# A change to a kernel

A Trainium2 kernel in Tile for eight cores. Each change is traced through the code before it is run; then its result is given, and at the end why.

## The inputs

From the reference program:

~~~python
kernel_name = 'mk_sandwich_d2_jaxref_r4_d745db'
~~~

The reference program's inputs, by name, type and shape, before any split over the cores:

~~~text
L0_attn_x: bfloat16 [4, 1024, 256]
L0_attn_wq: bfloat16 [256, 256]
L0_attn_bq: bfloat16 [256]
L0_attn_wk: bfloat16 [256, 256]
L0_attn_bk: bfloat16 [256]
L0_attn_wv: bfloat16 [256, 256]
L0_attn_bv: bfloat16 [256]
L0_attn_wo: bfloat16 [256, 256]
L0_attn_bo: bfloat16 [256]
L0_ffn_sg_w: bfloat16 [512, 256]
L0_ffn_su_w: bfloat16 [512, 256]
L0_ffn_sd_w: bfloat16 [256, 512]
L0_ffn_router_w: bfloat16 [8, 256]
L0_ffn_routing_bias: bfloat16 [8]
L0_ffn_wg: bfloat16 [8, 512, 256]
L0_ffn_wu: bfloat16 [8, 512, 256]
L0_ffn_wd: bfloat16 [8, 256, 512]
L1_attn_Wq: bfloat16 [256, 256]
L1_attn_bq: bfloat16 [256]
L1_attn_Wk: bfloat16 [256, 64]
L1_attn_bk: bfloat16 [64]
L1_attn_Wv: bfloat16 [256, 64]
L1_attn_bv: bfloat16 [64]
L1_attn_Wo: bfloat16 [256, 256]
L1_attn_bo: bfloat16 [256]
L1_ffn_gate_w: bfloat16 [8, 256]
L1_ffn_W1: bfloat16 [8, 384, 256]
L1_ffn_W2: bfloat16 [8, 256, 192]
L1_ffn_Ws1: bfloat16 [768, 256]
L1_ffn_Ws2: bfloat16 [256, 384]
~~~

## The kernel

This version passes the check below.

~~~python
import concourse.bass as bass
import concourse.tile as tile
from concourse import mybir
from concourse.masks import make_identity
BF = mybir.dt.bfloat16
F32 = mybir.dt.float32
FR = mybir.dt.float32r
ALU = mybir.AluOpType
ACT = mybir.ActivationFunctionType
AX = mybir.AxisListType
RG = [list(range(8))]
SHIFT = 160.0
def input_shard_spec():
    r8 = ("core_a", "core_b", "hbm")
    r4 = ("core_a", "core_b")
    return {
        "L0_attn_x": (None, r8, None),
        "L0_ffn_wg": (r8, None, None),
        "L0_ffn_wu": (r8, None, None),
        "L0_ffn_wd": (r8, None, None),
        "L0_ffn_sg_w": (r4, "hbm"),
        "L0_ffn_su_w": (r4, "hbm"),
        "L0_ffn_sd_w": ("hbm", r4),
        "L1_ffn_W1": (r8, None, None),
        "L1_ffn_W2": (r8, None, None),
    }
def kernel(tc, ins, outs):
    nc = tc.nc
    out = outs[0]
    with tc.sbuf_pool(name="cst", bufs=1) as cst, tc.sbuf_pool(name="wk", bufs=2) as wk, tc.sbuf_pool(
        name="wk3", bufs=3
    ) as wk3, tc.sbuf_pool(name="wk8", bufs=7) as wk8, tc.psum_pool(name="psc", bufs=2) as psc, tc.psum_pool(name="pgen", bufs=2) as pgen, tc.psum_pool(
        name="pacc", bufs=1
    ) as pacc, tc.psum_pool(name="pav", bufs=1) as pav:
        def ct(shape, dt, name):
            return cst.tile(shape, dt, name=name)
        with tc.manual_schedule():
            emit(tc, nc, ins, out, cst, wk, wk3, wk8, psc, pgen, pacc, pav)
def emit(tc, nc, ins, out, cst, wk, wk3, wk8, psc, pgen, pacc, pav):
    def ct(shape, dt, name):
        return cst.tile(shape, dt, name=name)
    kp = "(k p) n -> p k n"
    DMA = nc.sync.dma_start
    x0 = ct([128, 4, 256], BF, "x0")
    wkv = ct([128, 2, 512], BF, "wkv")
    bkvr = ct([1, 512], BF, "bkvr")
    bqr = ct([1, 256], BF, "bqr")
    bor = ct([1, 256], BF, "bor")
    wq0 = ct([128, 2, 256], BF, "wq0")
    wo0 = ct([128, 2, 256], BF, "wo0")
    sgu = ct([128, 3, 128], BF, "sgu")
    wg = ct([128, 4, 256], BF, "wg")
    wu = ct([128, 4, 256], BF, "wu")
    wd = ct([128, 2, 512], BF, "wd")
    row = "(o n) -> o n"
    DMA2 = nc.scalar.dma_start
    DMA(out=x0[:, 0, :], in_=ins["L0_attn_x"][0, :, :])
    DMA2(out=x0[:, 1, :], in_=ins["L0_attn_x"][1, :, :])
    DMA(out=x0[:, 2, :], in_=ins["L0_attn_x"][2, :, :])
    DMA2(out=x0[:, 3, :], in_=ins["L0_attn_x"][3, :, :])
    DMA2(out=wkv[:, :, 0:256], in_=ins["L0_attn_wk"][:, :].rearrange(kp, p=128))
    DMA(out=wkv[:, :, 256:512], in_=ins["L0_attn_wv"][:, :].rearrange(kp, p=128))
    DMA(out=bkvr[:, 0:256], in_=ins["L0_attn_bk"][:].rearrange(row, o=1))
    DMA(out=bkvr[:, 256:512], in_=ins["L0_attn_bv"][:].rearrange(row, o=1))
    DMA(out=wg[:], in_=ins["L0_ffn_wg"][0, :, :].rearrange(kp, p=128))
    DMA(out=wu[:], in_=ins["L0_ffn_wu"][0, :, :].rearrange(kp, p=128))
    DMA(out=wd[:], in_=ins["L0_ffn_wd"][0, :, :].rearrange(kp, p=128))
    DMA(out=sgu[:, 0, :], in_=ins["L0_ffn_sg_w"][:, :])
    DMA(out=sgu[:, 1, :], in_=ins["L0_ffn_su_w"][:, :])
    DMA(out=sgu[:, 2, :], in_=ins["L0_ffn_sd_w"][:, :])
    DMA(out=wq0[:], in_=ins["L0_attn_wq"][:, :].rearrange(kp, p=128))
    DMA(out=bqr[:], in_=ins["L0_attn_bq"][:].rearrange(row, o=1))
    DMA(out=wo0[:], in_=ins["L0_attn_wo"][:, :].rearrange(kp, p=128))
    DMA(out=bor[:], in_=ins["L0_attn_bo"][:].rearrange(row, o=1))
    rw = ct([8, 256], BF, "rw")
    rb = ct([128, 8], BF, "rb")
    gw = ct([8, 256], BF, "gw")
    DMA(out=rw[:], in_=ins["L0_ffn_router_w"][:, :])
    DMA(out=rb[:], in_=ins["L0_ffn_routing_bias"][:].partition_broadcast(128))
    DMA(out=gw[:], in_=ins["L1_ffn_gate_w"][:, :])
    wq1r = ct([128, 2, 256], BF, "wq1r")
    wk1r = ct([128, 2, 64], BF, "wk1r")
    wv1 = ct([128, 2, 64], BF, "wv1")
    wo1 = ct([128, 2, 256], BF, "wo1")
    bo1 = ct([128, 256], BF, "bo1")
    bv1 = ct([128, 64], BF, "bv1")
    brq = ct([4, 4, 32], BF, "brq")
    brk = ct([1, 4, 32], BF, "brk")
    def loads1():
        DMA(out=wq1r[:], in_=ins["L1_attn_Wq"][:, :].rearrange(kp, p=128))
        DMA(out=wk1r[:], in_=ins["L1_attn_Wk"][:, :].rearrange(kp, p=128))
        DMA(out=wv1[:], in_=ins["L1_attn_Wv"][:, :].rearrange(kp, p=128))
        DMA(out=brq[:, :, 0:16], in_=ins["L1_attn_bq"][:].rearrange("(h g d) -> g h d", h=4, g=4))
        DMA(out=brk[0:1, :, 0:16], in_=ins["L1_attn_bk"][:].rearrange("(o h d) -> o h d", o=1, h=4))
        DMA(out=wo1[:], in_=ins["L1_attn_Wo"][:, :].rearrange(kp, p=128))
        DMA(out=bo1[:], in_=ins["L1_attn_bo"][:].partition_broadcast(128))
        DMA(out=bv1[:], in_=ins["L1_attn_bv"][:].partition_broadcast(128))
    nhalf = ct([128, 1], F32, "nhalf")
    nc.gpsimd.memset(nhalf[:], -0.5)
    ident = ct([128, 128], BF, "ident")
    make_identity(nc, ident[:])
    ones = ct([1, 512], BF, "ones")
    nc.vector.memset(ones[:], 1.0)
    identf = ct([128, 128], F32, "identf")
    nc.vector.tensor_copy(identf[:], ident[:])
    mask = ct([128, 8], F32, "mask")
    with nc.allow_low_precision("0/1 mask"):
        nc.vector.reduce_sum(mask[:], ident[:].rearrange("p (h e) -> p h e", e=16), axis=AX.X)
    nc.vector.memset(brq[:], 0.0)
    nc.vector.memset(brk[:], 0.0)
    nc.vector.memset(brq[:, :, 16:17], -SHIFT)
    nc.vector.memset(brk[:, :, 16:17], 1.0)
    loads1()
    wo0f = ct([128, 2, 256], FR, "wo0f")
    wq1 = ct([128, 2, 4, 4, 32], BF, "wq1")
    wk1 = ct([128, 2, 4, 32], BF, "wk1")
    def gen(dt=F32, n=512):
        return pgen.tile([128, n], dt, name="gen")
    def sct():
        return psc.tile([128, 2, 512], F32, name="sc")
    def hop(n):
        for _ in range(n):
            yield
    def transp(dst, src, np_=128):
        nc.tensor.transpose(dst, src, ident[0:np_, 0:np_])
    def copy(act, o, s):
        if act:
            nc.scalar.copy(o, s)
        else:
            nc.vector.tensor_copy(o, s)
    def stats(src):
        st = wk8.tile([128, 6], F32, name="st")
        mv = wk8.tile([128, 2], F32, name="mv")
        ve = wk8.tile([128, 1], F32, name="ve")
        rs = wk8.tile([128, 1], F32, name="rs")
        nc.vector.bn_stats(st[:], src)
        nc.vector.bn_aggr(mv[:], st[:])
        nc.gpsimd.tensor_scalar(ve[:], mv[:, 1:2], 1e-5, 1.0, ALU.add, ALU.mult)
        nc.gpsimd.tensor_tensor(rs[:], ve[:], nhalf[:], ALU.pow)
        return mv, rs
    def ln_tile(dst, src, mv, rs):
        nc.vector.tensor_scalar(dst, src, mv[:, 0:1], rs[:], ALU.subtract, ALU.mult)
    def drain(g):
        for _ in g:
            pass
    def seq(*gs):
        for g in gs:
            yield from g
    def par(main, *sides):
        acc = [0.0] * len(sides)
        live = [True] * len(sides)
        for _ in main:
            for k, (g, rate) in enumerate(sides):
                acc[k] += rate
                while live[k] and acc[k] >= 1:
                    acc[k] -= 1
                    live[k] = next(g, "end") != "end"
            yield
        gs = [g for (g, _), l in zip(sides, live) if l]
        while gs:
            gs = [g for g in gs if next(g, "end") != "end"]
            yield
    warm = gen()
    for k in range(30):
        nc.tensor.matmul(warm[:, 0:128], ident[:], ident[:], start=True, stop=True)
    xT0 = ct([128, 2, 512], BF, "xT0")
    kvc = ct([128, 4, 2, 17], F32, "kvc")
    qT0 = ct([128, 2, 512], FR, "qT0")
    ln0 = [stats(x0[:, b, :]) for b in range(4)]
    def l0_in(b):
        xn = wk3.tile([128, 256], BF, name="xn")
        ln_tile(xn[:], x0[:, b, :], *ln0[b])
        tp = gen(BF, 1024)
        for kk in range(2):
            transp(tp[:, kk * 128 : kk * 128 + 128], xn[:, kk * 128 : kk * 128 + 128])
        copy(
            b % 2,
            xT0[:, :, b * 128 : b * 128 + 128],
            tp[:, 0:256].rearrange("p (k t) -> p k t", k=2),
        )
    def l0_kv(p):
        ps = sct()
        for i in range(2):
            b = 2 * p + i
            for kk in range(2):
                nc.tensor.matmul(
                    ps[:, i, :], xT0[:, kk, b * 128 : b * 128 + 128], wkv[:, kk, :], start=kk == 0, stop=False
                )
            nc.tensor.matmul(ps[:, i, :], ones[:, 0:128], bkvr[:], start=False, stop=True)
        kf = wk.tile([128, 2, 256], BF, name="ct")
        vf = wk.tile([128, 2, 2, 129], BF, name="kve")
        mn = wk.tile([128, 2, 256], F32, name="wb")
        ex = wk.tile([128, 2, 256], F32, name="wb1")
        nc.gpsimd.memset(vf[:, :, :, 128:129], 1.0)
        nc.scalar.activation(mn[:], ps[:, :, 0:256], ACT.Relu, scale=-1.0)
        nc.scalar.activation(ex[:], mn[:], ACT.Exp, scale=-1.0)
        nc.scalar.copy(vf[:, :, :, 0:128], ps[:, :, 256:512].rearrange("p b (j n) -> p b j n", j=2))
        nc.vector.scalar_tensor_tensor(kf[:], ps[:, :, 0:256], 0.0, ex[:], ALU.max, ALU.add)
        return kf, vf
    def l0_state(b, kf, vf):
        ps = gen()
        for j in range(2):
            nc.tensor.matmul(
                ps[:, j * 129 : j * 129 + 129],
                kf[:, b % 2, j * 128 : j * 128 + 128],
                vf[:, b % 2, j, :],
                start=j == 0,
                stop=True,
                skip_group_check=True,
            )
        tm = wk.tile([128, 2, 8, 16], F32, name="tm")
        p3 = ps[:, 0:258].rearrange("p (j n) -> p j n", j=2)
        nc.vector.tensor_tensor(
            tm[:],
            p3[:, :, 0:128].rearrange("p j (h e) -> p j h e", e=16),
            mask[:].unsqueeze(1).unsqueeze(3).to_broadcast([128, 2, 8, 16]),
            ALU.mult,
        )
        nc.vector.reduce_sum(kvc[:, b, :, 0:16], tm[:].rearrange("p j h e -> p j e h"), axis=AX.X)
        nc.vector.tensor_copy(kvc[:, b, :, 16], p3[:, :, 128])
    mym = [ct([128, n], BF, "mym%d" % i) for i, n in enumerate((1152, 768, 1536))]
    evm = [ct([128, 8, n], BF, "evm%d" % i) for i, n in enumerate((1152, 768, 1536))]
    mysh, evsh = mym[0][:, 0:384], evm[0][:, :, 0:384]
    myw = [mym[0][:, 384:1152], mym[1][:], mym[2][:, 0:768], mym[2][:, 768:1536]]
    evw = [evm[0][:, :, 384:1152], evm[1][:], evm[2][:, :, 0:768], evm[2][:, :, 768:1536]]
    myl = ct([128, 1280], BF, "myl")
    def w0_share():
        ps = pacc.tile([128, 1024], BF, name="acc")
        for k, a in enumerate((0, 2, 1)):
            transp(ps[:, k * 128 : k * 128 + 128], sgu[:, a, :])
        nc.scalar.copy(mysh[:, 0:256], ps[:, 0:256])
        nc.scalar.mul(mysh[:, 256:384], ps[:, 256:384], 0.5)
    def w0_expert(i):
        ps = (pav if i % 2 == 0 else pacc).tile([128, 1024], BF, name="av" if i % 2 == 0 else "acc")
        for kk in range(2):
            ks = slice(kk * 128, kk * 128 + 128)
            transp(ps[:, kk * 128 : kk * 128 + 128], wg[:, i, ks])
            transp(ps[:, 256 + kk * 128 : 384 + kk * 128], wu[:, i, ks])
            transp(ps[:, 512 + kk * 128 : 640 + kk * 128], wd[:, kk, i * 128 : i * 128 + 128])
        copy(i % 2 == 0, myw[i], ps[:, 0:768])
    def l0_q(j):
        ps = gen()
        js = slice(j * 128, j * 128 + 128)
        for kk in range(2):
            nc.tensor.matmul(ps[:], wq0[:, kk, js], xT0[:, kk, :], start=kk == 0, stop=False)
        nc.tensor.matmul(ps[:], bqr[:, js], ones[:], start=False, stop=True)
        mq = wk.tile([128, 512], F32, name="wb")
        eq = wk.tile([128, 512], F32, name="wb1")
        nc.scalar.activation(mq[:], ps[:], ACT.Relu, scale=-1.0)
        nc.scalar.activation(eq[:], mq[:], ACT.Exp, scale=-1.0)
        nc.vector.scalar_tensor_tensor(qT0[:, j, :], ps[:], 0.0, eq[:], ALU.max, ALU.add)
    l0_in(0)
    l0_in(1)
    l0_in(2)
    l0_in(3)
    kv0 = l0_kv(0)
    kv1 = l0_kv(1)
    w0_expert(0)
    w0_share()
    l0_state(0, *kv0)
    l0_state(1, *kv0)
    w0_expert(1)
    l0_state(2, *kv1)
    l0_state(3, *kv1)
    w0_expert(2)
    w0_expert(3)
    kva = ct([128, 8, 136], F32, "evl")
    dsts = [kva] + evm
    srcs = [kvc[:].rearrange("p b j e -> p (b j e)")] + [m[:] for m in mym]
    with tc.collective(replica_groups=RG, shared_outs=[e[:] for e in dsts], sems=4) as cc:
        incs = [
            cc.remote_dma_broadcast_einops(d[:], m, remote_sem=cc.sems[k], repeat="R p f -> S p R f")
            for k, (d, m) in enumerate(zip(dsts, srcs))
        ]
        for k, d in enumerate(dsts):
            cc.wait_inc(cc.sems[k], incs[k], acquire=[d[:]])
    def gather(dst, src):
        with tc.collective(replica_groups=RG, shared_outs=[dst[:]], sems=1) as cc:
            (rsem,) = cc.sems
            inc = cc.remote_dma_broadcast_einops(dst[:], src[:], remote_sem=rsem, repeat="R p f -> S p R f")
            cc.wait_inc(rsem, inc, acquire=[dst[:]])
    l0_q(0)
    l0_q(1)
    rwT = ct([128, 2, 8], F32, "rwT")
    gwT = ct([128, 2, 8], F32, "gwT")
    ps = gen(BF, 1024)
    for kk in range(2):
        ks = slice(kk * 128, kk * 128 + 128)
        transp(ps[:, kk * 8 : kk * 8 + 8], rw[:, ks], 8)
        transp(ps[:, 16 + kk * 8 : 24 + kk * 8], gw[:, ks], 8)
    nc.scalar.copy(rwT[:].rearrange("p k e -> p (k e)"), ps[:, 0:16])
    nc.scalar.copy(gwT[:].rearrange("p k e -> p (k e)"), ps[:, 16:32])
    nc.scalar.copy(wo0f[:], wo0[:])
    xr = ct([128, 4, 256], F32, "xr")
    xT = ct([128, 2, 512], BF, "xT")
    def chain(b, src, xin, rT, lg_of, act, lag):
        mv1, rs1 = stats(src)
        yield from hop(lag)
        t = wk.tile([128, 256], F32, name="ct")
        nmr = wk8.tile([128, 1], F32, name="nmr")
        nc.vector.scalar_tensor_tensor(t[:], src, rs1[:], xin, ALU.mult, ALU.add)
        nc.vector.scalar_tensor_tensor(nmr[:], mv1[:, 0:1], -1.0, rs1[:], ALU.mult, ALU.mult)
        mv2, rs2 = stats(t[:])
        nc.gpsimd.tensor_scalar(xr[:, b, :], t[:], 1.0, nmr[:], ALU.mult, ALU.add)
        yield from hop(lag)
        bt = slice(b * 128, b * 128 + 128)
        if rT is None:
            xf = wk.tile([128, 256], BF, name="xfb")
            ln_tile(xf[:], t[:], mv2, rs2)
            yield from hop(lag)
            ps = gen(BF, 1024)
            for kk in range(2):
                transp(ps[:, kk * 128 : kk * 128 + 128], xf[:, kk * 128 : kk * 128 + 128])
            copy(act, xT[:, :, bt], ps[:, 0:256].rearrange("p (k t) -> p k t", k=2))
            yield from hop(lag)
            return
        xf = wk.tile([128, 256], F32, name="xf")
        ln_tile(xf[:], t[:], mv2, rs2)
        yield from hop(lag)
        ps = gen()
        for kk in range(2):
            nc.tensor.transpose(ps[:, kk * 128 : kk * 128 + 128], xf[:, kk * 128 : kk * 128 + 128], identf[:])
        xTf = wk.tile([128, 2, 128], F32, name="tm")
        nc.vector.tensor_copy(xTf[:], ps[:, 0:256].rearrange("p (k t) -> p k t", k=2))
        if act:
            nc.scalar.copy(xT[:, :, bt], ps[:, 0:256].rearrange("p (k t) -> p k t", k=2))
        else:
            nc.gpsimd.tensor_copy(xT[:, :, bt], xTf[:])
        yield from hop(lag)
        ps = gen()
        for kk in range(2):
            nc.tensor.matmul(ps[:, 0:8], xTf[:, kk, :], rT[:, kk, :], start=kk == 0, stop=kk == 1)
        yield from lg_of(b, ps[:, 0:8])
    xw, wbs = {}, {}
    wts0 = [ct([128, 8], BF, "wts%d" % b) for b in range(4)]
    def bcast_w(dst, lhs, act):
        n = len(lhs)
        for q in range(0, n, 4):
            m = min(4, n - q)
            ps = gen()
            for k in range(m):
                nc.tensor.matmul(
                    ps[:, k * 128 : k * 128 + 128], lhs[q + k], ident[:], start=k == 0, stop=True, skip_group_check=True
                )
            copy(act, dst[:, q : q + m, :].rearrange("p e t -> p (e t)"), ps[:, 0 : m * 128])
            yield
    def small(n, dt=F32):
        return wk8.tile([128, 8], dt, name=n)
    def route0(act, lag=1):
        def f(b, lp):
            lg, th, pr, pm, m8 = small("lg"), small("th8"), small("pr"), small("pm"), small("m8")
            sm = wk8.tile([128, 1], F32, name="sm")
            wts = wts0[b]
            nc.vector.tensor_tensor(lg[:], lp, rb[:], ALU.add)
            nc.scalar.activation(th[:], lg[:], ACT.Tanh, scale=0.5)
            nc.vector.max(m8[:], lg[:])
            yield from hop(lag)
            nc.vector.tensor_scalar(pr[:], th[:], 1.0, None, ALU.add)
            nc.vector.scalar_tensor_tensor(pm[:], lg[:], m8[:, 1:2], pr[:], ALU.is_ge, ALU.mult)
            nc.vector.reduce_sum(sm[:], pm[:], axis=AX.X)
            nc.vector.reciprocal(sm[:], sm[:])
            nc.vector.tensor_scalar(wts[:], pm[:], sm[:], 0.5, ALU.mult, ALU.mult)
            yield
        return f
    def scale_x(b, act):
        wb = wk.tile([128, 8, 128], BF, name="wb")
        yield from bcast_w(wb, [wts0[b][:, e : e + 1].to_broadcast([128, 128]) for e in range(8)], act)
        xw[b] = wk.tile([128, 8, 2, 128], BF, name="xw")
        for e in range(8):
            nc.gpsimd.tensor_tensor(
                xw[b][:, e, :, :],
                xT[:, :, b * 128 : b * 128 + 128],
                wb[:, e : e + 1, :].to_broadcast([128, 2, 128]),
                ALU.mult,
            )
            if e % 2:
                yield
    def route1(act, lag):
        def f(b, lp):
            lg, pr, pm, m8, nm = small("lg"), small("pr"), small("pm"), small("m8"), small("th8")
            sm = wk8.tile([128, 1], F32, name="sm")
            wts = small("wts", BF)
            nc.vector.tensor_copy(lg[:], lp)
            nc.vector.max(m8[:], lg[:])
            nc.vector.tensor_scalar(nm[:], lg[:], m8[:, 0:1], None, ALU.subtract)
            nc.scalar.activation(pr[:], nm[:], ACT.Exp)
            yield from hop(lag)
            nc.vector.reduce_sum(sm[:], pr[:], axis=AX.X)
            nc.vector.scalar_tensor_tensor(pm[:], lg[:], m8[:, 1:2], pr[:], ALU.is_ge, ALU.mult)
            nc.vector.reciprocal(sm[:], sm[:])
            nc.vector.tensor_scalar(wts[:], pm[:], sm[:], 0.5, ALU.mult, ALU.mult)
            wr = wk.tile([128, 8, 64], BF, name="wr")
            nc.gpsimd.tensor_copy(wr[:], wts[:].unsqueeze(2).to_broadcast([128, 8, 64]))
            yield from hop(lag)
            lhs = []
            for p in range(4):
                for k in range(2):
                    lhs.append(wts[:, 2 * p + k : 2 * p + k + 1].to_broadcast([128, 128]))
                lhs.append(wr[:, 2 * p : 2 * p + 2, :].rearrange("p a c -> p (a c)"))
            wbs[b] = wk.tile([128, 12, 128], BF, name="wb1")
            yield from bcast_w(wbs[b], lhs, act)
        return f
    def ffn(units, silu, tiles, acc):
        n = len(units)
        hs = {}
        def gu(t):
            gl, ul, sc, _ = units[t]
            w = len(gl) * 128
            ps = tiles(t)
            first = True
            for side, lst in ((0, gl), (1, ul)):
                for s, (l0, l1, r0, r1) in enumerate(lst):
                    o = ps[:, side * w + s * 128 : side * w + s * 128 + 128]
                    nc.tensor.matmul(o, l0, r0, start=first, stop=False, skip_group_check=True)
                    nc.tensor.matmul(o, l1, r1, start=False, stop=True, skip_group_check=True)
                    first = False
            aa = wk3.tile([128, 256], BF, name="aa")
            hh = wk8.tile([128, 256], BF, name="hh")
            if silu:
                nc.scalar.activation(aa[:, 0:w], ps[:, 0:w], ACT.Silu)
            else:
                th = wk3.tile([128, 256], BF, name="th")
                nc.scalar.activation(th[:, 0:w], ps[:, 0:w], ACT.Tanh, scale=0.5)
                nc.vector.scalar_tensor_tensor(aa[:, 0:w], th[:, 0:w], 1.0, ps[:, 0:w], ALU.add, ALU.mult)
            if silu:
                nc.vector.scalar_tensor_tensor(hh[:, 0:w], aa[:, 0:w], 2.0, ps[:, w : 2 * w], ALU.mult, ALU.mult)
            else:
                nc.vector.tensor_tensor(hh[:, 0:w], aa[:, 0:w], ps[:, w : 2 * w], ALU.mult)
            if sc is not None:
                nc.gpsimd.tensor_tensor(hh[:, 0:w], hh[:, 0:w], sc, ALU.mult)
            hs[t] = hh
        def down(t):
            ds = units[t][3]
            hh = hs.pop(t)
            for s, d in enumerate(ds):
                nc.tensor.matmul(
                    acc[:],
                    hh[:, s * 128 : s * 128 + 128],
                    d,
                    start=(t == 0 and s == 0),
                    stop=(t == n - 1 and s == len(ds) - 1),
                    skip_group_check=True,
                )
        done = 0
        for t in range(n):
            gu(t)
            if t >= min(5, n - 2):
                for _ in range(2):
                    if done < t - 1:
                        down(done)
                        done += 1
            yield
        while done < n:
            down(done)
            done += 1
            yield
    def gen_tiles(t):
        return gen()
    def mix_tiles(t):
        return sct()[:, 0, :] if t % 2 else gen()
    accs = {}
    def ffn0(b, silu, tiles):
        bt = slice(b * 128, b * 128 + 128)
        x0r = (xT[:, 0, bt], xT[:, 1, bt])
        units = []
        for ip in range(2):
            g, u, d = [], [], []
            for i in (2 * ip, 2 * ip + 1):
                g.append((evsh[:, 2 * i, 0:128], evsh[:, 2 * i + 1, 0:128]) + x0r)
                u.append((evsh[:, 2 * i, 256:384], evsh[:, 2 * i + 1, 256:384]) + x0r)
                d.append(evsh[:, 2 * i : 2 * i + 2, 128:256])
            units.append((g, u, None, d))
        for ip in range(2):
            for e in range(8):
                xe = (xw[b][:, e, 0, :], xw[b][:, e, 1, :])
                g, u, d = [], [], []
                for i in (2 * ip, 2 * ip + 1):
                    W = evw[i]
                    g.append((W[:, e, 0:128], W[:, e, 128:256]) + x0r)
                    u.append((W[:, e, 256:384], W[:, e, 384:512]) + xe)
                    d.append(W[:, e, 512:768])
                units.append((g, u, None, d))
        accs[b] = pacc.tile([128, 256], F32, name="acc")
        yield from ffn(units, silu, tiles, accs[b])
    KV = ct([128, 8, 136], FR, "KV")
    def l0_out(b, act, lag):
        kvs = wk8.tile([128, 2, 17], F32, name="kvs")
        nc.vector.reduce_sum(
            kvs[:].rearrange("p j e -> p (j e)"),
            kva[:, :, b * 34 : b * 34 + 34].rearrange("p r f -> p f r"),
            axis=AX.X,
        )
        for j in range(2):
            nc.vector.tensor_tensor(
                KV[:, 2 * b + j, 0:128].rearrange("p (h e) -> p h e", e=16),
                mask[:].unsqueeze(2).to_broadcast([128, 8, 16]),
                kvs[:, j, 0:16].unsqueeze(1).to_broadcast([128, 8, 16]),
                ALU.mult,
            )
        nc.vector.tensor_tensor(
            KV[:, 2 * b : 2 * b + 2, 128:136],
            mask[:].unsqueeze(1).to_broadcast([128, 2, 8]),
            kvs[:, :, 16].unsqueeze(2).to_broadcast([128, 2, 8]),
            ALU.mult,
        )
        yield from hop(lag)
        ps = gen()
        for j in range(2):
            nc.tensor.matmul(
                ps[:, j * 136 : j * 136 + 136],
                qT0[:, j, b * 128 : b * 128 + 128],
                KV[:, b * 2 + j, :],
                start=j == 0,
                stop=True,
                skip_group_check=True,
            )
        zz = wk8.tile([128, 2, 8], F32, name="zz")
        z = wk8.tile([128, 2, 8], F32, name="z")
        pv = ps[:, 0:272].rearrange("p (j f) -> p j f", j=2)
        nc.vector.tensor_scalar(zz[:], pv[:, :, 128:136], 1e-6, None, ALU.add)
        nc.vector.reciprocal(z[:], zz[:])
        att = wk.tile([128, 256], F32, name="mn")
        nc.vector.tensor_tensor(
            att[:].rearrange("p (j h e) -> p j h e", j=2, e=16),
            pv[:, :, 0:128].rearrange("p j (h e) -> p j h e", e=16),
            z[:].unsqueeze(3).to_broadcast([128, 2, 8, 16]),
            ALU.mult,
        )
        yield from hop(lag)
        tp = gen()
        for j in range(2):
            nc.tensor.transpose(tp[:, j * 128 : j * 128 + 128], att[:, j * 128 : j * 128 + 128], identf[:])
        aT = wk.tile([128, 256], FR, name="ex")
        copy(act, aT[:], tp[:, 0:256])
        yield from hop(lag)
        ps = sct()[:, 0, :]
        for j in range(2):
            nc.tensor.matmul(ps[:, 0:256], aT[:, j * 128 : j * 128 + 128], wo0f[:, j, :], start=j == 0, stop=False)
        nc.tensor.matmul(ps[:, 0:256], ones[:, 0:128], bor[:], start=False, stop=True)
        yield
        yield from chain(b, ps[:, 0:256], x0[:, b, :], rwT, route0(act, lag), act, lag)
    bq1T = ct([128, 4], F32, "bq1T")
    bk1T = ct([128, 1], F32, "bk1T")
    s4 = ct([128, 4, 256], F32, "s4")
    kve, q1 = {}, {}
    def att_setup():
        nc.gpsimd.memset(wq1[:], 0.0)
        nc.gpsimd.memset(wk1[:], 0.0)
        for kk in range(2):
            nc.gpsimd.tensor_copy(
                wq1[:, kk, :, :, 0:16], wq1r[:, kk, :].rearrange("p (h g d) -> p g h d", h=4, g=4)
            )
            nc.gpsimd.tensor_copy(wk1[:, kk, :, 0:16], wk1r[:, kk, :].rearrange("p (h d) -> p h d", h=4))
        ps = gen(BF, 1024)
        transp(ps[:, 0:4], brq[:].rearrange("g h d -> g (h d)"), 4)
        transp(ps[:, 4:5], brk[:].rearrange("g h d -> g (h d)"), 1)
        nc.vector.tensor_copy(bq1T[:], ps[:, 0:4])
        nc.vector.tensor_copy(bk1T[:], ps[:, 4:5])
        yield
    def att_pre(b, lag):
        bt = slice(b * 128, b * 128 + 128)
        kvm = wk.tile([128, 196], BF, name="kvm")
        kve[b] = wk.tile([128, 8, 196], BF, name="kve")
        q1[b] = wk.tile([128, 4, 128], BF, name="q1")
        nc.gpsimd.memset(kvm[:, 128:196], 1.0)
        ps = gen()
        for kk in range(2):
            nc.tensor.matmul(
                ps[:, 0:128], wk1[:, kk, :, :].rearrange("p h d -> p (h d)"), xT[:, kk, bt], start=kk == 0, stop=kk == 1, skip_group_check=True
            )
        for kk in range(2):
            nc.tensor.matmul(ps[:, 128:192], xT[:, kk, bt], wv1[:, kk, :], start=False, stop=kk == 1, skip_group_check=True)
        nc.vector.tensor_scalar(kvm[:, 0:128], ps[:, 0:128], bk1T[:, 0:1], None, ALU.add)
        nc.vector.tensor_tensor(
            kvm[:, 128:196].rearrange("p (h e) -> p h e", e=17)[:, :, 0:16],
            ps[:, 128:192].rearrange("p (h d) -> p h d", d=16),
            bv1[:].rearrange("p (h d) -> p h d", d=16),
            ALU.add,
        )
        gather(kve[b], kvm)
        yield
        ps = gen()
        for g in range(4):
            for kk in range(2):
                nc.tensor.matmul(
                    ps[:, g * 128 : g * 128 + 128],
                    wq1[:, kk, g, :, :].rearrange("p h d -> p (h d)"),
                    xT[:, kk, bt],
                    start=(g == 0 and kk == 0),
                    stop=kk == 1,
                    skip_group_check=True,
                )
        nc.vector.tensor_tensor(
            q1[b][:],
            ps[:].rearrange("p (g t) -> p g t", g=4),
            bq1T[:].unsqueeze(2).to_broadcast([128, 4, 128]),
            ALU.add,
        )
        yield
    avs, ats = {}, {}
    def att(b, fill):
        av = avs[b] = pav.tile([128, 512], F32, name="av")
        ees = {}
        def score(t):
            c, hp = t // 2, t % 2
            ps = sct()
            for i in range(fill):
                nc.tensor.matmul(ps[:, i % 2, :], ident[:], xT0[:, 0, :], start=True, stop=True)
            for i in range(2):
                h = hp * 2 + i
                hs = slice(32 * h, 32 * h + 32)
                nc.tensor.matmul(
                    ps[:, i, :],
                    kve[b][hs, c, 0:128],
                    q1[b][hs, :, :].rearrange("p g t -> p (g t)"),
                    start=True,
                    stop=True,
                )
            ees[t] = wk3.tile([128, 2, 4, 128], BF, name="ee")
            nc.scalar.activation(
                ees[t][:].rearrange("p s g t -> p (s g t)"), ps[:].rearrange("p s n -> p (s n)"), ACT.Exp, scale=0.25
            )
        def value(t):
            c, hp = t // 2, t % 2
            ee = ees.pop(t)
            for i in range(8):
                h, g = 2 * hp + i // 4, i % 4
                o = (g * 4 + h) * 17
                nc.tensor.matmul(
                    av[:, o : o + 17],
                    ee[:, i // 4, i % 4, :],
                    kve[b][:, c, 128 + 17 * h : 145 + 17 * h],
                    start=(t == 0 and i == 0),
                    stop=(c == 7),
                    skip_group_check=True,
                )
        score(0)
        for t in range(16):
            if t < 15:
                score(t + 1)
            if t:
                value(t - 1)
            yield
        value(15)
        av = avs[b]
        a3 = av[:, 0:272].rearrange("p (n e) -> p n e", e=17)
        rc = wk.tile([128, 16], F32, name="rc")
        nc.vector.reciprocal(rc[:], a3[:, :, 16])
        at = ats[b] = wk.tile([128, 256], BF, name="att")
        nc.vector.tensor_tensor(
            at[:].rearrange("p (n e) -> p n e", e=16),
            a3[:, :, 0:16],
            rc[:].unsqueeze(2).to_broadcast([128, 16, 16]),
            ALU.mult,
        )
    def att_post(b, act, lag):
        yield from hop(lag)
        at = ats[b]
        tp = gen(BF, 1024)
        for j in range(2):
            transp(tp[:, j * 128 : j * 128 + 128], at[:, j * 128 : j * 128 + 128])
        aT = wk.tile([128, 256], BF, name="aT")
        copy(act, aT[:], tp[:, 0:256])
        yield from hop(lag)
        po = gen()
        for j in range(2):
            nc.tensor.matmul(po[:, 0:256], aT[:, j * 128 : j * 128 + 128], wo1[:, j, :], start=j == 0, stop=j == 1)
        nc.vector.tensor_tensor(s4[:, b, :], po[:, 0:256], bo1[:], ALU.add)
        yield
        yield from chain(b, s4[:, b, :], xr[:, b, :], gwT, route1(act, lag), act, lag)
    evl = ct([128, 8, 1280], BF, "evl")
    w1 = ct([128, 3, 256], BF, "wg")
    w2 = ct([128, 2, 256], BF, "wu")
    ws1 = ct([128, 6, 256], BF, "ws1")
    ws2 = ct([128, 2, 384], BF, "wd")
    s1T = ct([128, 2, 768], BF, "s1T")
    s2T = ct([128, 3, 256], BF, "s2T")
    w2t = ct([128, 4, 256], BF, "w2t")
    tails = ct([128, 2, 2, 8, 64], BF, "tails")
    def l1_loads():
        DMA(out=w1[:], in_=ins["L1_ffn_W1"][0, :, :].rearrange(kp, p=128))
        w2src = ins["L1_ffn_W2"][0, :, :].rearrange(kp, p=128)
        DMA(out=w2[:, :, 0:192], in_=w2src)
        DMA(out=w2[:, :, 192:256], in_=w2src[:, :, 128:192])
        DMA(out=ws1[:], in_=ins["L1_ffn_Ws1"][:, :].rearrange(kp, p=128))
        DMA(out=ws2[:], in_=ins["L1_ffn_Ws2"][:, :].rearrange(kp, p=128))
    def l1_weights():
        ps = gen(BF, 1024)
        for kk in range(2):
            ks = slice(kk * 128, kk * 128 + 128)
            o = kk * 128
            transp(ps[:, o : o + 128], w1[:, 0, ks])
            tb = 512 + kk * 128
            transp(ps[:, tb : tb + 128], w1[:, 1, ks])
            transp(ps[:, 256 + o : 384 + o], w1[:, 2, ks])
        nc.scalar.copy(myl[:, 0:256], ps[:, 0:256])
        yt = ps[:, 512:768].rearrange("p (k c) -> p k c", k=2)
        y2 = ps[:, 256:512].rearrange("p (k c) -> p k c", k=2)
        d0 = myl[:, 256:512].rearrange("p (k c) -> p k c", k=2)
        nc.scalar.copy(myl[:, 512:640].rearrange("p (k c) -> p k c", k=2), yt[:, :, 0:64])
        nc.scalar.copy(d0[:, :, 0:64], yt[:, :, 64:128])
        nc.scalar.copy(d0[:, :, 64:128], y2[:, :, 0:64])
        nc.scalar.copy(myl[:, 640:768].rearrange("p (k c) -> p k c", k=2), y2[:, :, 64:128])
        yield
        ps = gen(BF, 1024)
        for hh in range(2):
            transp(ps[:, hh * 128 : hh * 128 + 128], w2[:, hh, 0:128])
            transp(ps[:, 256 + hh * 128 : 384 + hh * 128], w2[:, hh, 128:256])
        nc.scalar.copy(myl[:, 768:1280], ps[:, 0:512])
        gather(evl, myl)
        yield
        for kk in range(2):
            ks = slice(kk * 128, kk * 128 + 128)
            ps = gen(BF, 1024)
            for m in range(6):
                transp(ps[:, m * 128 : m * 128 + 128], ws1[:, m, ks])
            nc.scalar.mul(s1T[:, kk, 0:384], ps[:, 0:384], 0.5)
            nc.scalar.copy(s1T[:, kk, 384:768], ps[:, 384:768])
            yield
        ps = gen(BF, 1024)
        for hh in range(2):
            for m in range(3):
                transp(ps[:, m * 256 + hh * 128 : m * 256 + hh * 128 + 128], ws2[:, hh, m * 128 : m * 128 + 128])
        nc.scalar.copy(s2T[:].rearrange("p m d -> p (m d)"), ps[:, 0:768])
        yield
    def l1_tails():
        for p in range(4):
            nc.gpsimd.tensor_copy(w2t[0:64, p, :], evl[0:64, 2 * p, 1024:1280])
            nc.gpsimd.tensor_copy(w2t[64:128, p, :], evl[64:128, 2 * p + 1, 1024:1280])
            nc.gpsimd.tensor_copy(tails[:, p // 2, p % 2, :, :], evl[:, :, 512 + p * 64 : 576 + p * 64])
            yield
    def ffn1(b, silu, tiles):
        bt = slice(b * 128, b * 128 + 128)
        xr0 = (xT[:, 0, bt], xT[:, 1, bt])
        wb = wbs[b]
        subs = []
        for m in range(3):
            ms = slice(m * 128, m * 128 + 128)
            gs = slice(384 + m * 128, 512 + m * 128)
            subs.append(((s1T[:, 0, gs], s1T[:, 1, gs]) + xr0, (s1T[:, 0, ms], s1T[:, 1, ms]) + xr0, s2T[:, m, :]))
        for p in range(4):
            for t in range(2):
                e = 2 * p + t
                subs.append(
                    (
                        (evl[:, e, 256:384], evl[:, e, 384:512]) + xr0,
                        (evl[:, e, 0:128], evl[:, e, 128:256]) + xr0,
                        evl[:, e, 768:1024],
                    )
                )
            pr = slice(2 * p, 2 * p + 2)
            subs.append(
                (
                    tuple(tails[:, 1, kk, pr, :].rearrange("p a c -> p (a c)") for kk in range(2)) + xr0,
                    tuple(tails[:, 0, kk, pr, :].rearrange("p a c -> p (a c)") for kk in range(2)) + xr0,
                    w2t[:, p, :],
                )
            )
        parts = [(0, 2), (2, 3)] + [(k, k + 2) for k in range(3, 15, 2)]
        units = []
        for a, z in parts:
            sc = None if a < 3 else wb[:, a - 3 : z - 3, :].rearrange("p a t -> p (a t)")
            s = subs[a:z]
            units.append(([k[0] for k in s], [k[1] for k in s], sc, [k[2] for k in s]))
        accs[b] = pacc.tile([128, 256], F32, name="acc")
        yield from ffn(units, silu, tiles, accs[b])
    def out_post(b):
        acc = accs[b]
        mv, rs = stats(acc[:])
        yield
        ys = wk.tile([128, 256], F32, name="ct")
        ob = wk.tile([128, 256], BF, name="ob")
        oall = ct([128, 8, 256], BF, "KV")
        ln_tile(ys[:], acc[:], mv, rs)
        nc.vector.tensor_tensor(ob[:], ys[:], xr[:, b, :], ALU.add)
        gather(oall, ob)
        yield
        DMA(out=out[b, :, :].rearrange("(r p) f -> p r f", p=128), in_=oall[:])
    def post0(b, act, lag):
        yield from hop(lag - 1)
        yield from chain(b, accs[b][:], xr[:, b, :], None, None, act, lag)
        yield from att_pre(b, lag)
    l1_loads()
    drain(
        par(
            l0_out(0, True, 1),
            (l0_out(1, True, 1), 1),
            (seq(hop(3), l0_out(2, True, 1)), 1),
            (seq(hop(3), l0_out(3, True, 1)), 1),
            (att_setup(), 0.5),
        )
    )
    drain(scale_x(0, True))
    drain(par(ffn0(0, True, mix_tiles), (scale_x(1, True), 0.4), (l1_weights(), 0.3)))
    drain(par(ffn0(1, True, mix_tiles), (post0(0, True, 2), 1), (scale_x(2, True), 0.4)))
    drain(
        par(
            att(0, 0),
            (ffn0(2, False, gen_tiles), 1.2),
            (post0(1, False, 2), 1),
            (scale_x(3, False), 0.5),
            (l1_tails(), 0.25),
        )
    )
    drain(par(att(1, 0), (ffn0(3, False, gen_tiles), 1.2), (post0(2, False, 2), 1), (att_post(0, False, 2), 1.3)))
    drain(
        par(
            att(2, 1),
            (post0(3, False, 2), 1),
            (att_post(1, False, 2), 1.3),
            (seq(ffn1(0, False, gen_tiles), out_post(0)), 0.7),
        )
    )
    drain(
        par(
            att(3, 1),
            (att_post(2, False, 2), 1.6),
            (seq(ffn1(1, False, gen_tiles), out_post(1)), 0.7),
        )
    )
    drain(par(att_post(3, True, 1), (ffn1(2, False, gen_tiles), 0.7)))
    drain(par(ffn1(3, True, mix_tiles), (out_post(2), 0.5)))
    drain(out_post(3))
~~~

## The check

Each version is built for the chip and then run in the instruction-level simulator with its race detector on. The run must end, and the outputs must be finite and agree with the reference within bounds. A version can fail by a data race, a semaphore race, a deadlock, NaN or inf, wrong values, a read of memory that it has not written, or a refusal by the build. The simulator fills memory that was never written with NaN and refuses most reads of bytes that still belong to an earlier tile. Tile gives a tile its slot at its first write; tiles of one tag take their slots in the order in which the code first writes them, while other ready work may be reordered; a deadlock over slots is found when the kernel is built. The race detector takes semaphore waits and drains, with what follows from them, as order. Queue order serves between TensorE's matmuls and transposes, except in the row-tile case below; on another engine it does not order a compute instruction's write after an earlier compute instruction's read, whatever the distance. It also counts as data races, when nothing orders them, two engines on one PSUM bank and 32-partition quadrant, reads included; two matmuls from different row tiles of one tiling mode into one bank and quadrant; and two Pool instructions in which different Q7 cores both read or both write the same 16 partitions, the cores being counted from each operand's start partition. A wait on an engine's compute instruction covers its earlier compute instructions. Most reads of SBUF or PSUM bytes last written under another tensor's name are refused, padding included.

## Change 1, to the kernel above

~~~diff
--- before.py
+++ after.py
@@ -10,6 +10,8 @@
 AX = mybir.AxisListType
 RG = [list(range(8))]
 SHIFT = 160.0
+DEN_LO = 1e-30
+DEN_HI = 1e30
 def input_shard_spec():
     r8 = ("core_a", "core_b", "hbm")
     r4 = ("core_a", "core_b")
@@ -103,6 +105,8 @@
     nc.vector.memset(ones[:], 1.0)
     identf = ct([128, 128], F32, "identf")
     nc.vector.tensor_copy(identf[:], ident[:])
+    onef = ct([128, 1], F32, "onef")
+    nc.vector.memset(onef[:], 1.0)
     mask = ct([128, 8], F32, "mask")
     with nc.allow_low_precision("0/1 mask"):
         nc.vector.reduce_sum(mask[:], ident[:].rearrange("p (h e) -> p h e", e=16), axis=AX.X)
@@ -597,7 +601,7 @@
             ALU.add,
         )
         yield
-    avs, ats = {}, {}
+    avs, ats, bads = {}, {}, {}
     def att(b, fill):
         av = avs[b] = pav.tile([128, 512], F32, name="av")
         ees = {}
@@ -642,8 +646,25 @@
                 value(t - 1)
             yield
         value(15)
-        av = avs[b]
-        a3 = av[:, 0:272].rearrange("p (n e) -> p n e", e=17)
+        avc = avs[b] = wk.tile([128, 16, 17], F32, name="avc")
+        nc.vector.tensor_copy(avc[:].rearrange("p n e -> p (n e)"), av[:, 0:272])
+        d = avc[:, :, 16]
+        lim = wk.tile([128, 16], F32, name="lim")
+        bad = bads[b] = wk.tile([128, 16], F32, name="bad")
+        nc.vector.tensor_scalar(lim[:], d, DEN_LO, DEN_HI, ALU.max, ALU.min)
+        nc.vector.tensor_tensor(bad[:], lim[:], d, ALU.not_equal)
+    def att_safe(b, lag):
+        yield from hop(lag)
+        ps = gen()
+        nc.tensor.matmul(ps[0:1, 0:16], onef[:], bads[b][:], start=True, stop=True)
+        flag = wk.tile([1, 1], mybir.dt.int32, name="flag")
+        nc.vector.reduce_max(flag[:], ps[0:1, 0:16], axis=AX.X)
+        yield from hop(lag)
+        E = mybir.EngineType
+        rv = nc.values_load(flag[:], engines=[E.PE, E.Activation, E.DVE], min_val=0, max_val=2048)
+        with tc.If(rv > 0):
+            att_true_max(b)
+        a3 = avs[b]
         rc = wk.tile([128, 16], F32, name="rc")
         nc.vector.reciprocal(rc[:], a3[:, :, 16])
         at = ats[b] = wk.tile([128, 256], BF, name="att")
@@ -653,7 +674,51 @@
             rc[:].unsqueeze(2).to_broadcast([128, 16, 16]),
             ALU.mult,
         )
+    def att_true_max(b):
+        kv, q = kve[b], q1[b]
+        mx = wk3.tile([128, 4, 4, 32], F32, name="ee")
+        nc.vector.memset(mx[:], 0.0)
+        for g in range(4):
+            for h in range(4):
+                hs = slice(32 * h, 32 * h + 32)
+                ps = sct()
+                for i in range(2):
+                    nc.tensor.matmul(
+                        ps[:, i, :], q[hs, g, :], kv[hs, 4 * i : 4 * i + 4, 0:128], start=True, stop=True
+                    )
+                nc.vector.reduce_max(mx[:, g, h, 16:17], ps[:].rearrange("p s n -> p (s n)"), axis=AX.X)
+        for g in range(4):
+            ps = gen()
+            nc.tensor.transpose(ps[:, 0:128], mx[:, g, :, :].rearrange("p h d -> p (h d)"), identf[:])
+            nc.vector.tensor_tensor(q[:, g, :], q[:, g, :], ps[:, 0:128], ALU.subtract)
+        av = gen()
+        for c in range(8):
+            for hp in range(2):
+                ps = sct()
+                for i in range(2):
+                    h = hp * 2 + i
+                    hs = slice(32 * h, 32 * h + 32)
+                    nc.tensor.matmul(
+                        ps[:, i, :], kv[hs, c, 0:128], q[hs, :, :].rearrange("p g t -> p (g t)"), start=True, stop=True
+                    )
+                ee = wk3.tile([128, 2, 4, 128], BF, name="ee")
+                nc.scalar.activation(
+                    ee[:].rearrange("p s g t -> p (s g t)"), ps[:].rearrange("p s n -> p (s n)"), ACT.Exp, scale=0.25
+                )
+                for i in range(8):
+                    h, g = 2 * hp + i // 4, i % 4
+                    o = (g * 4 + h) * 17
+                    nc.tensor.matmul(
+                        av[:, o : o + 17],
+                        ee[:, i // 4, i % 4, :],
+                        kv[:, c, 128 + 17 * h : 145 + 17 * h],
+                        start=(c == 0 and hp == 0 and i == 0),
+                        stop=(c == 7),
+                        skip_group_check=True,
+                    )
+        nc.vector.tensor_copy(avs[b][:].rearrange("p n e -> p (n e)"), av[:, 0:272])
     def att_post(b, act, lag):
+        yield from att_safe(b, lag)
         yield from hop(lag)
         at = ats[b]
         tp = gen(BF, 1024)
~~~

### Trace

1. Hunks in order.
 - Constants `DEN_LO`, `DEN_HI`.
 - `onef`: [128,1] F32 in `cst`, memset on Vector.
 - `bads` dictionary.
 - Tail of `att`: new `wk` tags `avc` [128,16,17] F32, `lim`, `bad` [128,16] F32. `avs[b]` becomes the SBUF copy of PSUM `av`.
 - `att_safe`: a `gen` PSUM tile, `flag` [1,1] int32 in `wk`, a register load on PE, Activation and DVE, a `tc.If`, then the old reciprocal and multiply.
 - `att_true_max`: uses tags `ee` (wk3), `sc`, `gen`, and rewrites `q1[b]` and `avs[b]`.
 - `att_post` begins with `yield from att_safe(b, lag)`.

2. Space, in bytes per partition, each tile rounded to 32.
 - `cst`: the tiles up to `wk1`, in code order with `ident`, `identf`, `mask`, `ones` and `wo0f`, come to 26,336. `xT0` 2048, `kvc` 544, `qT0` 4096, `mym` 6912, `evm` 55,296, `myl` 2560, tag `evl` 20,480, `rwT` and `gwT` 128, `xr` 4096, `xT` 2048, `wts` 128, `KV` 4352, `bq1T` and `bk1T` 64, `s4` 4096, `ws1` 3072, `s1T` 3072, `s2T` 1536, `w2t` 2048, `tails` 4096. Sum 147,008.
 - `wk` before: ct 1024, kve 3136, wb 2048, wb1 3072, tm 1024, xfb 512, xf 1024, xw 4096, wr 1024, mn 1024, ex 1024, kvm 416, q1 1024, rc 64, att 512, aT 512, ob 512 = 22,048; times 2 = 44,096.
 - `wk3`: (512+512+512+2048)×3 = 10,752. `wk8`: 1184×7 = 8288.
 - Before: 210,144. Growth: 32 for `onef`, and (1088+64+64+32)×2 = 2496. After: 212,672.
 - The Trainium skill's SBUF page gives about 208 KiB usable, 212,992. Spare is at most 320 bytes. It fits, but narrowly; any small reserve that the kernel text does not show could consume it. This stays the first open risk.

3. PSUM. psc 2×2 banks, pgen 2, pacc 1, pav 1 = 8 banks. `avc`, `bad` and `lim` are SBUF and no new PSUM tag appears. Unchanged.

4. Tail of `att`. `av[:, 0:272]` is 16×17 columns; every group (g*4+h)*17 from 0 to 255+17 is written by `value(0..15)`. `nc.vector.tensor_copy` takes one PSUM input and writes all of `avc`. `d` is a strided [128,16] view of it, all written. `lim` is max then min with immediates; `bad` compares two SBUF tensors starting in quadrant 0. Could a good denominator be altered? Max and min return d itself for 1e-30 ≤ d ≤ 1e30, so `bad` is 0.0 exactly. With `-SHIFT` the exponent is 0.25·(s−160); for s near 0 each term is about e^-40, 4e-18, and 1024 keys give about 4e-15. In range, so the branch is normally not taken.

5. The flag. `nc.tensor.matmul(ps[0:1, 0:16], onef[:], bads[b][:], ...)`: K=128, M=1, N=16, both F32, start and stop set. `onef` is fully written by its memset. `nc.vector.reduce_max(flag[:], ps[0:1, 0:16], axis=AX.X)` reads exactly the 16 written columns on one partition and writes int32 into SBUF, legal there. Is a max into int32 a low-precision accumulation? Max adds nothing, and sums of 0/1 up to 128 are exact; `max_val=2048` holds. How strict the builder's test is does not show in the lines.

6. Register and branch. Engines PE, Activation and DVE get the value. What runs inside `att_true_max`? `nc.tensor`, `nc.vector` and `nc.scalar` only; no gpsimd, no DMA, no gather. So every engine with work in the branch holds the value. No collective lies inside, so cores taking different paths would not miss a remote increment. Are yields inside the `with`? None, so `par` cannot interleave other generators into the block.

7. Slots at the branch. `ee` has 3. `att(b+1)` yields after `score(t+1)` and `value(t-1)`, so tiles t and t+1 are live, for instance 0 and 1 at t=0, 4 and 5 at t=4. One slot is free. `mx` is 4·4·32·4 = 2048 bytes, the tag's size. It takes the free slot, its last reader is the transpose for g=3, and then each of 16 inner `ee` tiles is written, used by 8 matmuls and dropped before the next. Could that cycle with the outer tiles? Only if an inner tile had to take the slot of ee t, whose `value(t)` comes after the branch. Tile allocates from a free pool, so the released slot serves. `gen`: no other generator holds one over a yield (`gu`, `chain`, `att_pre` and `att_post` read theirs before yielding), and `av = gen()` takes one of two. `sc`: the activation reads it in the same trip, so none is held.

8. Lifetimes into the next phase. `kve` and `q1` have 2 slots; `att_true_max(0)` now reads `kve[0]` while `att(1)` runs, and `post0(2)` writes `kve[2]` into that slot. Which comes first in the code? `att_safe(0)` does hop 2 and hop 2, so the branch comes at the fifth resumption, about trip 4 at rate 1.3. `post0(2)` does hop 1 and four hops of 2 before `att_pre`, about trip 10. The readers precede the first writer, so the slot wait points backward. The same counts hold for b=1 with `kve[3]`. For b=2 and 3 no later `kve` exists. Remote writes into the slot go through the `shared_outs` collective as before.

9. `avc`, `bad`: `att(2)` writes its pair at the end of its phase, after `att_post(0)` (previous phase) has been drained. Two slots suffice. `flag`, `rc`, `att` follow the same spacing.

10. The branch's content, should it be built only. Scores: stationary `q[hs, g, :]` [32,128], moving `kv[hs, 4*i:4*i+4, 0:128]` 4×128 = 512 columns, one bank each; K=32 on rows 32h. Do different row tiles share a bank? Within one `ps` both matmuls have the same h; the next h takes another tile, and reuse waits for `reduce_max`. In the second loop h differs by i, in separate banks. Transposes are F32 with `identf` into F32 PSUM; row 32h+16 gets the max and every other row 0, and `q` subtracts it with one PSUM operand. Since K's row 16 is 1, that lowers each score by its row's max. Consistent.

11. `rc` and `at` read `avs[b]`, now an F32 SBUF tile indexed [:, :, 16] and [:, :, 0:16]; the shapes match the former `a3`. `ats[b]` is set before `att_post` reads it, as `att_safe` runs first in the same generator. Values are those of the PSUM read.

12. Weighing. No race, slot cycle, unwritten read or value change was found. The riskiest new access is the deferred read of `kve[b]` and `q1[b]`; step 8's resumption counts put it ahead of the slot's next writer. Residual risk is the narrow SBUF margin of step 2 and the builder's handling of the int32 reduction and branch under `manual_schedule`, none of it shown to fail. The forecast is a pass, with a build refusal as the main alternative.

Verdict before the run: it passes the check (chance of passing: 66 in 100).

### Result

The version deadlocked.

~~~text
concourse.bass_interp.DeadlockException: Deadlock detected!
Tile ee_2204 (needed by I-2203, BassTileConditionalBlock from kernel.py::665) is waiting for a slot of tag 'ee' (without tag= or offset=, a tile's tag is its name) of pool 'wk3' (bufs=3); only 2 of that tag's slots are held (by ee_2121, ee_2153), but this control-flow block can't start until as many are free as its body uses.
If the tiles on a line above must be live at the same time, raise bufs= for their tag or give some of them another tag.
Core 0, ins I-2493, InstReciprocal from kernel.py::669 deadlocked waiting for instruction I-2491, InstTensorCopy from kernel.py::719 to complete in instruction I-2493
Core 0, ins I-2493, InstReciprocal from kernel.py::669 deadlocked waiting for instruction I-2203, BassTileConditionalBlock from kernel.py::665 to start in instruction I-2493
Core 0, ins I-2495, InstTensorTensor from kernel.py::671 deadlocked waiting for instruction I-2491, InstTensorCopy from kernel.py::719 to complete in instruction I-2495
Core 0, ins I-2495, InstTensorTensor from kernel.py::671 deadlocked waiting for instruction I-2493, InstReciprocal from kernel.py::669 to complete in instruction I-2495
Core 0, ins I-2497, InstMatmult from kernel.py::616 deadlocked waiting for instruction I-2479, InstMatmult from kernel.py::701 to start in instruction I-2497
Core 0, ins I-2497, InstMatmult from kernel.py::616 deadlocked waiting for instruction I-2203, BassTileConditionalBlock from kernel.py::665 to start in instruction I-2497
Core 0, ins I-2498, InstMatmult from kernel.py::616 deadlocked waiting for instruction I-2479, InstMatmult from kernel.py::701 to start in instruction I-2498
Core 0, ins I-2498, InstMatmult from kernel.py::616 deadlocked waiting for instruction I-2497, InstMatmult from kernel.py::616 to start in instruction I-2498
Core 0, ins I-2500, InstActivation from kernel.py::624 deadlocked waiting for instruction I-2497, InstMatmult from kernel.py::616 to complete in instruction I-2500
[cut]
~~~

## Trying a fix

The message says the block at line 665, `with tc.If(rv > 0):`, cannot start: `ee_2121` and `ee_2153` hold two of the three slots of tag 'ee', and the body needs more than the one left. `att(b+1)` yields with two scores whose `value` is still to come; these are likely the held tiles. Their `value` matmuls follow the block in the code, and the matmuls of line 616 already wait for it to start, so neither slot is freed. The lines `mx = wk3.tile(...)` and `ee = wk3.tile(...)` in `att_true_max` set this off. The list is cut. The body needs slots that nothing holds over it. Raising `bufs` would cost 2048 bytes per slot against at most 320 spare, so the dead 2048-byte tags `wo0f` and `x0` serve.

~~~diff
--- before.py
+++ after.py
@@ -677,5 +677,6 @@
     def att_true_max(b):
         kv, q = kve[b], q1[b]
-        mx = wk3.tile([128, 4, 4, 32], F32, name="ee")
+        mx = ct([128, 4, 4, 32], F32, "wo0f")
+        ee = ct([128, 2, 4, 128], BF, "x0")
         nc.vector.memset(mx[:], 0.0)
         for g in range(4):
@@ -702,5 +703,4 @@
                         ps[:, i, :], kv[hs, c, 0:128], q[hs, :, :].rearrange("p g t -> p (g t)"), start=True, stop=True
                     )
-                ee = wk3.tile([128, 2, 4, 128], BF, name="ee")
                 nc.scalar.activation(
                     ee[:].rearrange("p s g t -> p (s g t)"), ps[:].rearrange("p s n -> p (s n)"), ACT.Exp, scale=0.25
~~~

The last uses of `x0` and `wo0f` are in `l0_out`, drained before any `att`, so both slots are free at all four blocks. One tile of each tag is live in a body, and the rewrites of `ee` wait for its eight matmuls. The space total stays the same. The body also needs `sc` and `gen`, but their readers precede each yield. The remaining risk is a second fault behind the deadlock, in the register load or the branch; a pass is more likely. Chance of passing: 77 in 100.

The patched version passed the check.

The pass confirms that keeping both body tiles off tag `ee` ends the slot wait, and that the aliased tags fit; the patched version was not run on a chip. It cures the fault for the check. That the two holders are score tiles is read from the code, since no printed line names their writers. With the single `ee`, each `Exp` in the branch waits for the previous eight matmuls. The pass need not have exercised the branch's arithmetic.

## Why change 1 failed

A `tc.If` is scheduled as one discrete unit, and the message gives the rule that decides the case: the slots that the tiles allocated in its body use must be free before it starts, so a slot returned inside the body comes too late to help it start. Before the change, the two live score tiles had a third slot beside them and no block stood between them and their `value` matmuls.

On a chip. The build stops while the instructions are being ordered, so no program exists and nothing reaches a chip.

The trace in hindsight. Step 7 went wrong. It counted rightly that two `ee` tiles are live and one slot is free, then closed with "Tile allocates from a free pool, so the released slot serves". That assumed that a block can start on one free slot and pass it along from `mx` through the sixteen inner `ee` tiles. Setting the body's whole need under a tag of `bufs=3` against the two live score tiles would have shown the danger.

For `sc` and `gen` the same step asked whether another generator holds a tile over a yield, which is the right question for a block. The patched version still takes these tags inside the block trip by trip and passed. Step 12's finding of no slot cycle rested on step 7 and fell with it.

Step 2's total of 212,672 bytes was called the first open risk. The patched version passed with the same space, since its two tiles reuse the tags `wo0f` and `x0` within their sizes. The int32 reduction and the branch, step 12's other risk, passed too. Step 8 rightly compared the `kve` readers with later writers, but did not ask what the block itself holds back.

To carry over. When a change puts tile allocations inside a `tc.If`, count per tag the slots that the tiles allocated in the body use and require that many to be free at its start, beside tiles whose releasing reads come later in the code. The count does not go above the tag's slots: the patched body writes 32 `sc` tiles in turn through that tag's two slots, and it builds.
